# A change to a kernel

A Trainium2 kernel in raw Bass. Each change is traced through the code before it is run; then its result is given, and at the end why.

## The inputs

The reference program's inputs, by name, type and shape:

~~~text
x: float32 [32, 64, 256]
ctx_2048: float32 [32, 64, 256]
L0_attn_w_q: float32 [256, 2048]
L0_attn_b_q: float32 [2048]
L0_attn_w_k: float32 [256, 2048]
L0_attn_b_k: float32 [2048]
L0_attn_w_v: float32 [256, 2048]
L0_attn_b_v: float32 [2048]
L0_attn_w_o: float32 [2048, 256]
L0_attn_b_o: float32 [256]
L0_xattn_w: float32 [256]
L0_xattn_u: float32 [256]
L0_ffn_gate_w: float32 [16, 256]
L0_ffn_expert_up_w: float32 [16, 352, 256]
L0_ffn_expert_down_w: float32 [16, 256, 176]
L0_ffn_shared_up_w: float32 [704, 256]
L0_ffn_shared_down_w: float32 [256, 352]
L1_attn_Wq: float32 [256, 256]
L1_attn_Wk: float32 [256, 256]
L1_attn_Wv: float32 [256, 256]
L1_attn_Wout: float32 [256, 256]
L1_attn_lambda_q1: float32 [8]
L1_attn_lambda_k1: float32 [8]
L1_attn_lambda_q2: float32 [8]
L1_attn_lambda_k2: float32 [8]
L1_attn_rms_weight: float32 [16]
L1_xattn_decay: float32 []
L1_xattn_W_in: float32 [256, 256]
L1_xattn_b_in: float32 [256]
L1_xattn_W_out: float32 [256, 256]
L1_xattn_b_out: float32 [256]
L1_xattn_gamma: float32 [256]
L1_xattn_beta: float32 [256]
L1_ffn_weight: float32 [256, 256]
L1_ffn_rram_variation: float32 [256, 256]
~~~

## The kernel

This version passes the check below. Parts that the changes do not touch are left out, as marked.

~~~python
import math
import numpy as np
import concourse.bass as bass
from concourse import mybir
from contextlib import ExitStack
BATCH, SEQ, DIM = 32, 64, 256
P = 128
KC = DIM // P
TOK = 256
NBLK = BATCH * SEQ // TOK
TC = TOK // P
BB = TOK // SEQ
# ... lines 13 to 20 left out
NEXP, IEXP = 16, 176
TOPK = 4
ROWS_X = BATCH * SEQ + P
XW = DIM + 16
LAST = NBLK - 1
HALF = IEXP // 2
NCH = BATCH * SEQ // P
NSH = 2 * NCH
NTILE = BATCH * SEQ * TOPK // P + NEXP
NSTEP = NSH + NTILE
# ... lines 31 to 42 left out
class Chain:
    def __init__(self, eng, sem, block, per_block, first=0):
        self.eng, self.sem, self.per, self.n = eng, sem, per_block, 0
        self.base = first + block * per_block
# ... lines 47 to 59 left out
def memory(nc, st):
# ... lines 61 to 86 left out
    end = place(G0, ("stat", [P, TC, 6]), ("mv", [P, TC, 2]), ("rstd", [P, TC]), ("half", [P, TC]),
# ... lines 88 to 91 left out
                ("csum", [P, NSEQ]), ("zero", [P, XW]), ("gate_w", [P, KC, NEXP]),
# ... lines 93 to 98 left out
                ("rowid", [P, TC, NEXP]), ("rtop", [P, TC, 8]), ("same", [P, TC, TOPK, NEXP]),
                ("slot", [P, NCH, TOPK], i32), ("share", [P, NCH, TOPK]), ("tab", [P, 2], i32), ("ids", [P, NCH], i32), ("fill_i", [P, NEXP], i32),
# ... lines 101 to 142 left out
def attention_and_wkv(nc, T, sem, x, ctx_ch, w_qkv, w_o, b_qkv, b_o, wkv_wu, ident_h, mask_h,
                      decay_h, gate_h, tri_h, base_h, jcol_h, ids_h, blank_h,
                      x_mid, ctx_sum, ctx_total, xn_t, xs, yt, x_sh):
# ... lines 146 to 156 left out
    (stat, mv, rstd, half, kstat, kmv, krstd, gstat, gmv, grstd, rowmax, rowsum, rowinv, wu, keep,
     time_w, total_w, csum, zero) = (
        T[n] for n in """stat mv rstd half kstat kmv krstd gstat gmv grstd rowmax rowsum rowinv wu
        keep time_w total_w csum zero""".split())
    (gate_w, tri16, base0, base, lg, r2, gpad, grep, gtop, gsel, gmask, epad, erep, etop, esel, cw,
     chosen, chosen16, rowid, rtop, same, slot, share, tab, tab_f, cnt_i, jcol, ids, fill_i) = (
        T[n] for n in """gate_w tri16 base0 base lg r2 gpad grep gtop gsel gmask epad erep etop esel
        cw chosen chosen16 rowid rtop same slot share tab tab_f cnt_i jcol ids fill_i""".split())
    expd = shifted
    E2V, E2, EV, E, A, A2 = range(6)
# ... lines 167 to 233 left out
    d_scat = sem("d_scat")
# ... lines 235 to 248 left out
    tab_ready = sem("tab_ready")
# ... lines 250 to 267 left out
    def sync(sp):
# ... lines 269 to 301 left out
        for dst, src in ((gate_w, gate_h), (tri16, tri_h), (base0, base_h), (jcol, jcol_h),
                         (ids, ids_h), (zero, blank_h)):
            sp.dma_start(dst.ap(), src).then_inc(d_gate, 16)
        body(0, False)
        for n in range(QKV_AT[2], len(PIECES)):
            weights(n)
        sp.wait_ge(d_gate, 16 * 6)
        sp.dma_start(xs[1 + NEXP * ROWS_X:1 + NEXP * ROWS_X + P, :], zero[:, :]).then_inc(d_zero, 16)
        wkv_load(0)
        body(1, False)
        sp.wait_ge(time_chain, TIME_STEPS)
        sp.dma_start(ctx_total.rearrange("(a b) -> a b", a=1), total_w[0:1, :]).then_inc(d_total, 16)
        def tokens_store(i):
            sp.wait_ge(g_copied, i + 1)
            sp.dma_start(xn_t[i], xgt[:, :, :].rearrange("p k t -> p (k t)")).then_inc(d_tok, 16)
        wkv_store(0)
        for i in range(2, NBLK):
            wkv_load(i - 1)
            body(i, i == LAST)
            tokens_store(i - 2)
            wkv_store(i - 1)
        wkv_load(LAST)
        return {"tokens_store": tokens_store, "wkv_store": wkv_store}
    def gpsimd(pool):
        pool.memset(probs[:, :, :], 0.0).then_inc(s_set, 1)
        pool.memset(half[:, :], -0.5).then_inc(s_set, 1)
        pool.memset(xg[:, :, :, :], 0.0).then_inc(s_set, 1)
        for t in (gpad, gsel, epad, esel):
            pool.memset(t.ap(), -1.0).then_inc(s_set, 1)
        pool.wait_ge(s_set, 7)
        def norm_rstd(i):
            pool.wait_ge(ln_var, i + 1)
            pool.tensor_tensor(rstd[:, :], mv[:, :, 1], half[:, :], ALU.pow).then_inc(ln_rstd, 1)
        def k_rstd(i):
            pool.wait_ge(kvar, i + 1)
            pool.tensor_tensor(krstd[:, :], kmv[:, :, 1], half[:, :], ALU.pow).then_inc(krs, 1)
        def scale_probs(n):
            pool.wait_ge(inv_done, n + 1)
            wait(pool, t_done, 2 * n)
            for s in range(2):
                r = slice(SEQ * s, SEQ * s + SEQ)
                pool.tensor_tensor(
                    probs[r, :, SEQ * s:SEQ * s + SEQ], expd[r, :, :],
                    rowinv[r, :].unsqueeze(2).broadcast_to([SEQ, TC * GH, SEQ]), ALU.mult
                ).then_inc(probs_ready, 1)
                pool.wait_ge(probs_ready, 2 * n + s + 1)
        def residual(i):
            pool.wait_ge(d_res, 16 * (i + 1))
            pool.tensor_tensor(xres[:, :, :], xres[:, :, :],
                               bo_row[:, :].unsqueeze(1).broadcast_to([P, TC, DIM]),
                               ALU.add).then_inc(res_ready, 1)
        def weigh(i):
            pool.wait_ge(args_ready, i + 1)
            pool.wait_ge(d_ctx, 16 * (i + 1))
            pool.tensor_tensor(top[:, :, 0:SEQ], vch[:, :, :],
                               time_w[:, :].unsqueeze(1).broadcast_to([P, NSEQ, SEQ]),
                               ALU.mult).then_inc(c_weighed, 1)
            pool.wait_ge(c_weighed, i + 1)
            ch = Chain(pool, c_chain, i, HALVINGS - 1)
            for n in range(1, HALVINGS):
                h = SEQ >> n
                ch(pool.tensor_tensor(top[:, :, 0:h], top[:, :, 0:h], top[:, :, h:2 * h], ALU.add))
            ch.end()
            wait(pool, d_csum, 16 * i)
            pool.tensor_tensor(csum[:, :].unsqueeze(2), top[:, :, 0:1], top[:, :, 1:2], ALU.add
                               ).then_inc(c_summed, 1)
# ... lines 368 to 374 stand in the diff
            if b == 0 and n == 0:
                pool.wait_ge(d_gate, 16 * 6)
            done = TC * TOPK * b + n
            if n == 0:
                pool.wait_ge(share_ready, b + 1)
            if k == 0:
                pool.tensor_copy(xg[:, b % 2, c, DIM:DIM + 1].bitcast(mybir.dt.int32),
                                 ids[:, TC * b + c:TC * b + c + 1]).then_inc(id_set, 1)
            pool.tensor_copy(xg[:, b % 2, c, DIM + 1:DIM + 2], share[:, TC * b + c, k:k + 1]
                             ).then_inc(id_set, 1)
            pool.wait_ge(id_set, done + done // TOPK + 2)
# ... lines 386 to 392 stand in the diff
            if not last:
                norm_rstd(i + 1)
            residual(i)
            for j in range(NGRP):
                b = i - 2 if j == NGRP - 1 else i - 3
                n = 2 * ((j + 1) % NGRP)
                if j < NGRP - 1 and b >= 0:
                    scatter(b, n)
                if not (last and j == NGRP - 1):
                    scale_probs(NGRP * i + j + 1)
                if j == 1 and not first:
                    weigh(i - 1)
                if j == NGRP - 1 and b >= 0:
                    scatter(b, n)
                if b >= 0:
                    scatter(b, n + 1)
            if not first:
                g_rstd(i - 1)
        norm_rstd(0)
        pool.wait_ge(d_const, 16 * 5)
        scale_probs(0)
        body(0, True, False)
# ... lines 415 to 421 stand in the diff
            wait(pe, k_copied, i - 1)
            for c in range(TC):
                for k in range(KC):
                    mm = nc.tensor.transpose(p_misc[:, k * TOK + c * P:k * TOK + c * P + P],
                                             xn[:, c, k * P:k * P + P], ident[:, :])
            mm.then_inc(xt_done, 1)
        def split3(out, l_hi, l_lo, r_hi, r_lo, start, stop):
            nc.tensor.matmul(out, l_hi, r_hi, start=start, stop=False, skip_group_check=True)
            nc.tensor.matmul(out, l_hi, r_lo, start=False, stop=False, skip_group_check=True)
            return nc.tensor.matmul(out, l_lo, r_hi, start=False, stop=stop, skip_group_check=True)
        def project_qk(n, g, hh):
            if hh < 2:
                wait(pe, v_copied, 2 * n - 1 + hh)
            else:
                pe.wait_ge(qk_copied, GH * n + hh - 1)
            for o in range(2):
                for k in range(KC):
                    cols = slice(hh * D0, hh * D0 + D0)
                    mm = split3(p_proj[hh % 2][:, o * TOK:o * TOK + TOK],
                                w_hi[:, g, o, k, cols], w_lo[:, g, o, k, cols],
                                xt_hi[:, k, :], xt_lo[:, k, :], k == 0, k == KC - 1)
            mm.then_inc(qk_done, 1)
        def project_v(n, g, c):
            pe.wait_ge(qk_copied, GH * n + 3 + c)
            for k in range(KC):
                cols = slice(c * P, c * P + P)
                mm = split3(p_proj[c][:, :], xt_hi[:, k, cols], xt_lo[:, k, cols],
                            w_hi[:, g, 2, k, :], w_lo[:, g, 2, k, :], k == 0, k == KC - 1)
            mm.then_inc(v_done, 1)
        def scores(n, par):
            pe.wait_ge(qk_copied, GH * (n + 1))
            wait(pe, shift_done, n)
            flat = p_score[:, :, :].rearrange("p a b -> p (a b)")
            nc.tensor.matmul(flat, ident16[:, :], mask16[:, :], start=True, stop=False,
                             skip_group_check=True)
            for c in range(TC):
                for hh in range(GH):
                    for s in range(2):
                        t0 = c * P + s * SEQ
                        mm = nc.tensor.matmul(
                            p_score[SEQ * s:SEQ * s + SEQ, c * GH + hh, :],
                            qk[:, par, hh, 0, t0:t0 + SEQ], qk[:, par, hh, 1, t0:t0 + SEQ],
                            start=False, stop=True, skip_group_check=True)
            mm.then_inc(scores_done, 1)
        def transpose_probs(n):
            pe.wait_ge(probs_ready, 2 * n + 2)
            wait(pe, pt_copied, 2 * n)
            for a in range(2):
                for e in range(GH // 2):
                    for c in range(TC):
                        mm = nc.tensor.transpose(p_pt[a][:, e * TC + c, :],
                                                 probs[:, c * GH + a * 2 + e, :], ident[:, :])
                mm.then_inc(t_done, 1)
        def mix_values(n, a, par):
            pe.wait_ge(pt_copied, 2 * n + a + 1)
            pe.wait_ge(v_copied, 2 * n + 2)
            wait(pe, at_split, 2 * n + a)
            for e in range(GH // 2):
                for c in range(TC):
                    hh = a * 2 + e
                    mm = nc.tensor.matmul(p_pv[:, e, c * P:c * P + P],
                                          v[:, par, c, hh * D0:hh * D0 + D0],
                                          pt[:, a, e * TC + c, :], start=True, stop=True)
# ... lines 485 to 548 left out
        def slot_(i, j, first, last):
# ... lines 550 to 553 left out
            if more:
                if nxt == 0:
                    pe.wait_ge(x_split, i + 2)
                if first and j < 2:
# ... lines 558 to 575 left out
            if j == 0 and not first:
                k_transpose(i - 1, i + 1)
            if first:
# ... lines 579 to 581 left out
            if more:
                if first and j < 2:
# ... lines 584 to 586 left out
            if j == 3 and not first:
                y_transpose(i - 1, i + 1 if last else i + 2)
            project_out(m, i, j, 1)
        def body(i, first, last):
            for j in range(NGRP):
                slot_(i, j, first, last)
# ... lines 593 to 612 left out
    def scalar(act):
# ... lines 614 to 617 left out
        def x_hi(i):
            act.wait_ge(xt_done, i + 1)
            wait(act, v_done, 2 * NGRP * i)
            nc.scalar.activation(xt_hi[:, :, :].rearrange("p a b -> p (a b)"), p_misc[:, :],
                                 ACT.Copy).then_inc(xt_hi_done, 1)
# ... lines 623 to 664 left out
        def body(i, first, last):
            for j in range(NGRP):
# ... lines 667 to 683 left out
                if j == 0 and not first:
                    wkv_k(i - 1)
                attn_hi(m, j, 1)
                if first and j < NGRP - 1:
                    for n in range(SPLIT[j], SPLIT[j + 1]):
                        weights_hi(n)
                if j == 1 and not first:
                    wkv_exp(i - 1)
                if j == 1 and not last:
                    x_hi(i + 1)
        act.wait_ge(d_ident, 16)
        nc.scalar.activation(ident16[:, :], ident[:, :], ACT.Copy).then_inc(s_const16, 1)
        x_hi(0)
# ... lines 697 to 711 left out
        act.dma_start(yt.rearrange("(p r) d -> p r d", p=P),
                      zero[:, 0:DIM].unsqueeze(1).broadcast_to([P, ROWS_X // P, DIM])
                      ).then_inc(d_zero, 16)
        act.dma_start(x_sh[0:P, :], zero[:, 0:DIM]).then_inc(d_zero, 16)
# ... lines 716 to 719 left out
    def vector(dve):
# ... lines 721 to 748 left out
        def x_lo(i):
            dve.wait_ge(xt_hi_done, i + 1)
            nc.vector.tensor_tensor(xt_lo[:, :, :].rearrange("p a b -> p (a b)"), p_misc[:, :],
                                    xt_hi[:, :, :].rearrange("p a b -> p (a b)").bitcast(f32),
                                    ALU.subtract).then_inc(x_split, 1)
# ... lines 754 to 897 left out
        def g_apply(b):
            dve.wait_ge(g_rs, b + 1)
            wait(dve, d_scat, 16 * TC * TOPK * (b - 1))
# ... lines 901 to 959 left out
        def g_slots(b):
# ... lines 961 to 975 left out
            nc.vector.tensor_copy(slot[:, TC * b:TC * b + TC, :], rtop[:, :, 0:TOPK]
                                  ).then_inc(slots_ready, 1)
            assert ch.n == 27
        def g_share(b):
            ch = Chain(dve, g_chain, b, G_STEPS)
            ch.n = 27
            full = [P, TC, TOPK, NEXP]
            ch(nc.vector.tensor_tensor(same[:, :, :, :], rowid[:, :, :].unsqueeze(2).broadcast_to(full),
                                       rtop[:, :, 0:TOPK].unsqueeze(3).broadcast_to(full),
# ... lines 985 to 990 left out
        def tables():
# ... lines 992 to 1010 left out
            ch(nc.vector.scalar_tensor_tensor(t_of, e_of, float(ROWS_X), t_of, ALU.mult, ALU.add))
            nc.vector.tensor_copy(fill_i[:, :], base[:, :]).then_inc(tab_ready, 1)
            nc.vector.tensor_scalar(tab[:, 0:1], t_of, float(1 + NEXP * ROWS_X), None, ALU.min
                                    ).then_inc(tab_ready, 1)
            nc.vector.tensor_scalar(tab[:, 1:2], e_of, float(NEXP - 1), None, ALU.min
                                    ).then_inc(tab_ready, 1)
# ... lines 1017 to 1027 left out
        def body(i, first, last):
            for j in range(NGRP):
# ... lines 1030 to 1033 left out
                if j == 0:
                    if not first:
# ... lines 1036 to 1048 left out
                if j == 1 and not first:
# ... lines 1050 to 1052 left out
                if j == 3 and not first:
                    wkv_y(i - 1)
                if j == 2 and not first:
# ... lines 1056 to 1060 left out
                if first and j < NGRP - 1:
                    for n in range(SPLIT[j], SPLIT[j + 1]):
                        weights_lo(n)
                if j == 2 and not first:
                    wkv_mix(i - 1)
                if j == 1 and not last:
                    x_lo(i + 1)
                if j == 1 and i >= 2:
                    g_top(i - 2)
                if j == 3 and not first:
# ... lines 1071 to 1073 left out
                if first and j == NGRP - 1:
# ... lines 1075 to 1079 left out
        x_lo(0)
# ... lines 1081 to 1102 left out
    seen = dict(d_tok=d_tok, d_mid=d_mid, d_scat=d_scat, tab_ready=tab_ready, wo_done=wo_done,
                k_copied=k_copied, d_csum=d_csum, d_total=d_total, yt_done=yt_done,
                scores_done=scores_done, share_ready=share_ready, c_summed=c_summed,
                w_hi_done=w_hi_done, w_lo_done=w_lo_done, ln_chain=ln_chain, k_chain=k_chain,
                sm_chain=sm_chain, time_chain=time_chain, s_set=s_set, keep_exp=keep_exp,
                d_const=d_const, ln_var=ln_var, kvar=kvar, g_var=g_var, ln_rstd=ln_rstd, krs=krs,
                g_rs=g_rs, d_zero=d_zero)
    return {"sync": sync, "gpsimd": gpsimd, "tensor": tensor, "scalar": scalar, "vector": vector}, seen
def experts(nc, T, sem, A, xn_t, x_mid, xs, yt, x_sh, w_up, w_down):
    f32, f32r = mybir.dt.float32, mybir.dt.float32r
    ALU, ACT = mybir.AluOpType, mybir.ActivationFunctionType
    (sh_hi, sh_lo, sh_dn, up_hi, up_lo, down, e_stage, xe, et_hi, et_lo, act_e, act_t, y_sb, x2e, ident,
     tab, fill_i, zero) = (T[n] for n in """sh_hi sh_lo sh_dn up_hi up_lo down e_stage xe et_hi et_lo act_e act_t y_sb
     x2e ident tab fill_i zero""".split())
    bank = T["banks"]
    p_gu = bank[0:2]
    p_y, p_xt, p_at = bank[2], bank[3], bank[4]
    at_view = p_at[0:HALF, 0:2 * P]
    d_w = [sem(f"d_w{n}") for n in range(NSTG_E)]
    d_e = [sem(f"d_e{n}") for n in range(NDE)]
    d_x2e = [sem(f"d_x2e{n}") for n in range(2)]
    d_sh = [sem(f"d_sh{n}") for n in range(2)]
    d_y = [sem(f"d_y{n}") for n in range(2)]
    d_pad = sem("d_pad")
    up_hi_done, up_lo_done = A["w_hi_done"], A["w_lo_done"]
    et_done = sem("et_done")
    et_hi_done = sem("et_hi_done")
    et_split = sem("et_split")
    up_done = sem("up_done")
    tanh_done = sem("tanh_done")
    lift_done = sem("lift_done")
    act_ready = sem("act_ready")
    at_done = sem("at_done")
    at_copied = sem("at_copied")
    low_done = sem("low_done")
    sh_ready = sem("sh_ready")
    y_out = sem("y_out")
    gone = dict(d_y=d_y, d_sh=d_sh, y_out=y_out)
    def source(s):
        return s // 2 if s < NSH else NCH + s - NSH
    def expert_slot(w):
        return (sh_hi[:, w], sh_lo[:, w]) if w < 2 else (up_hi[:, w - 2], up_lo[:, w - 2])
    def outputs_read(s):
        return s // 2 if s < NSH else NCH + s - NSH
    def sync(sp, tail):
        def weights(w):
            if w >= NSTG_E:
                sp.wait_ge(up_lo_done, A_PIECES + w - NSTG_E + 1)
            e = w - 2
            sp.dma_start(e_stage[:, w % NSTG_E, :], w_up[:, e]).then_inc(d_w[w % NSTG_E], 16)
            sp.dma_start(down[:, e], w_down[:, e]).then_inc(d_w[w % NSTG_E], 16)
        def stage(w):
            sp.dma_start(e_stage[:, w, :], w_up[:, w + NEXP]).then_inc(d_w[w], 16)
        def lower(w):
            sp.dma_start(sh_dn[:, w], w_down[:, w + NEXP]).then_inc(d_w[w], 16)
        def tokens(ch):
            b, c = ch // TC, ch % TC
            sp.wait_ge(A["d_tok"], 16 * (b + 1))
            wait(sp, et_split, ch - NDE + 1)
            sp.dma_start(xe[:, ch % NXE, 0:DIM].rearrange("p (k t) -> p k t", k=KC),
                         xn_t[b].rearrange("p (k t) -> p k t", k=KC)[:, :, c * P:c * P + P]
                         ).then_inc(d_e[ch % NDE], 16)
        def rows(r):
            q = NCH + r
# ... lines 1167 to 1181 stand in the diff
            sp.dma_start(x2e[:, ch % 2, :], x_mid[ch * P:ch * P + P, :]).then_inc(d_x2e[ch % 2], 16)
        def store_shared(ch):
            sp.wait_ge(sh_ready, ch + 1)
            sp.dma_start(x_sh[P + ch * P:2 * P + ch * P, :], x2e[:, ch % 2, :]).then_inc(d_sh[ch % 2], 16)
        sp.wait_ge(A["scores_done"], NGRP * NBLK)
        stage(0)
        stage(1)
        sp.wait_ge(A["wo_done"], 2 * NGRP * NBLK)
        tokens(0)
        lower(0)
        lower(1)
        tokens(1)
        residual(0)
        residual(1)
        weights(2)
        tokens(2)
        weights(3)
        tokens(3)
        for s in range(NSTEP + 4):
            if s < NSH and s % 2 == 0:
                if 4 + s // 2 < NEXP + 2:
                    weights(4 + s // 2)
                if s >= 4:
                    residual(s // 2)
            if s == 1:
                tail["tokens_store"](LAST - 1)
            if s == 8:
                tail["wkv_store"](LAST)
            if s == 11:
                tail["tokens_store"](LAST)
            if s < NSH and s % 2 == 1:
                ch = (s - 1) // 2
                if ch + 4 < NCH:
# ... lines 1215 to 1228 stand in the diff
                    rows(r + 3)
                tail["constants"](r)
    def tensor(pe, tail):
        experts_of = {}
        def split3(out, l_hi, l_lo, r_hi, r_lo, start, stop):
            nc.tensor.matmul(out, l_hi, r_hi, start=start, stop=False, skip_group_check=True)
            nc.tensor.matmul(out, l_hi, r_lo, start=False, stop=False, skip_group_check=True)
            return nc.tensor.matmul(out, l_lo, r_hi, start=False, stop=stop, skip_group_check=True)
        def turn(q):
            pe.wait_ge(d_e[q % NDE], 16 * (q // NDE + 1))
            wait(pe, et_split, q)
            for k in range(KC):
                mm = nc.tensor.transpose(p_xt[:, k * P:k * P + P], xe[:, q % NXE, k * P:k * P + P],
                                         ident[:, :])
            mm.then_inc(et_done, 1)
        def up(s):
            q = source(s)
            pe.wait_ge(et_split, q + 1)
            wait(pe, act_ready, s - 1)
            if s < NSH:
                if s < 2:
                    pe.wait_ge(up_lo_done, A_PIECES + s + 1)
                w_hi, w_lo = sh_hi[:, s % 2], sh_lo[:, s % 2]
            else:
                r = s - NSH
                if r < NEXP:
                    pe.wait_ge(up_lo_done, A_PIECES + r + 3)
                if r == 0:
                    pe.wait_ge(A["tab_ready"], 3)
                e = experts_of[r] = pe.value_load(tab[r:r + 1, 1:2], min_val=0, max_val=NEXP - 1)
                w_hi, w_lo = (t[:, bass.ds(e, 1)].rearrange("p a k d -> p (a k) d") for t in (up_hi, up_lo))
            for k in range(KC):
                mm = split3(p_gu[s % 2][:, 0:2 * IEXP], et_hi[:, q % 2, k * P:k * P + P],
                            et_lo[:, q % 2, k * P:k * P + P], w_hi[:, k, :], w_lo[:, k, :],
                            k == 0, k == KC - 1)
            mm.then_inc(up_done, 1)
        def turn_act(s):
            pe.wait_ge(act_ready, s + 1)
            wait(pe, at_copied, s)
            for h in range(2):
                mm = nc.tensor.transpose(p_at[0:HALF, h * P:h * P + P],
                                         act_e[:, s % 2, h * HALF:h * HALF + HALF], ident[:, :])
            mm.then_inc(at_done, 1)
        def low(s):
            pe.wait_ge(at_copied, s + 1)
            if s < NSH:
                first, last = s % 2 == 0, s % 2 == 1
                if first:
                    wait(pe, sh_ready, s // 2)
                w = sh_dn[:, s % 2]
            else:
                first = last = True
                pe.wait_ge(sh_ready, NCH)
                wait(pe, y_out, s - NSH)
                w = down[:, bass.ds(experts_of[s - NSH], 1)].rearrange("p a h d -> p (a h) d")
            for h in range(2):
                mm = nc.tensor.matmul(p_y[:, 0:DIM], act_t[:, s % 2, h * P:h * P + P], w[:, h, :],
                                      start=first and h == 0, stop=last and h == 1)
            mm.then_inc(low_done, 1)
        tail["g_transpose"](LAST - 1)
# ... lines 1289 to 1307 stand in the diff
                tail["rank"](LAST - 1, NBLK)
            if s == 6:
                tail["y_transpose"](LAST, NBLK)
            if s == 8:
                tail["g_transpose"](LAST)
            if s == 9:
                tail["gate"](LAST)
            if s == 12:
                tail["rank"](LAST, NBLK)
            tail["sums"](s - NSH)
    def scalar(act, tail):
        def weights_hi(w):
            act.wait_ge(d_w[w % NSTG_E], 32 * (w // NSTG_E + 1))
            nc.scalar.activation(expert_slot(w)[0].rearrange("p k d -> p (k d)"),
                                 e_stage[:, w % NSTG_E, :], ACT.Copy).then_inc(up_hi_done, 1)
        def x_hi(q):
            if q < NCH:
                act.wait_ge(d_e[q % NDE], 16 * (q // NDE + 1))
                src = xe[:, q % NXE, 0:DIM]
                wait(act, up_done, 2 * (q - 1))
            else:
                act.wait_ge(et_done, q - NCH + 1)
                src = p_xt[:, 0:KC * P]
                act.wait_ge(up_done, 2 * min(q - 1, NCH) + max(q - 1 - NCH, 0))
            nc.scalar.activation(et_hi[:, q % 2, :], src, ACT.Copy).then_inc(et_hi_done, 1)
        def tanh(s):
            act.wait_ge(up_done, s + 1)
            wait(act, at_done, s - 1)
            nc.scalar.activation(act_e[:, s % 2, :], p_gu[s % 2][:, 0:IEXP], ACT.Tanh, scale=0.5
                                 ).then_inc(tanh_done, 1)
        def at_copy(s):
            act.wait_ge(at_done, s + 1)
            wait(act, low_done, s - 1)
            nc.scalar.activation(act_t[:, s % 2, :], at_view, ACT.Copy).then_inc(at_copied, 1)
        tail["g_copy"](LAST - 1)
        tail["g_exp"](LAST - 1)
        tail["wkv_k"](LAST)
        weights_hi(0)
# ... lines 1346 to 1360 stand in the diff
            if s == 2:
                tail["wkv_exp"](LAST)
            if s == 8:
                tail["g_copy"](LAST)
            if s == 10:
                tail["g_exp"](LAST)
            tail["constants"](s - NSH)
    def vector(dve, tail):
        def weights_lo(w):
            dve.wait_ge(up_hi_done, A_PIECES + w + 1)
            hi, lo = expert_slot(w)
            nc.vector.tensor_tensor(lo.rearrange("p k d -> p (k d)"), e_stage[:, w % NSTG_E, :],
                                    hi.rearrange("p k d -> p (k d)").bitcast(f32), ALU.subtract
                                    ).then_inc(up_lo_done, 1)
        def x_lo(q):
            dve.wait_ge(et_hi_done, q + 1)
            src = xe[:, q % NXE, 0:DIM] if q < NCH else p_xt[:, 0:KC * P]
            nc.vector.tensor_tensor(et_lo[:, q % 2, :], src, et_hi[:, q % 2, :].bitcast(f32),
                                    ALU.subtract).then_inc(et_split, 1)
        def lift(s):
            dve.wait_ge(tanh_done, s + 1)
            a, gu = act_e[:, s % 2, :], p_gu[s % 2]
            nc.vector.scalar_tensor_tensor(a, a, 1.0, gu[:, 0:IEXP], ALU.add, ALU.mult
                                           ).then_inc(lift_done, 1)
            dve.wait_ge(lift_done, s + 1)
            nc.vector.tensor_tensor(a, gu[:, IEXP:2 * IEXP], a, ALU.mult).then_inc(act_ready, 1)
        def take(s):
            if s < NSH:
                ch = s // 2
                dve.wait_ge(low_done, s + 1)
                dve.wait_ge(d_x2e[ch % 2], 16 * (ch // 2 + 1))
                nc.vector.scalar_tensor_tensor(x2e[:, ch % 2, :], p_y[:, 0:DIM], 0.5, x2e[:, ch % 2, :],
                                               ALU.mult, ALU.add).then_inc(sh_ready, 1)
            else:
                r = s - NSH
                dve.wait_ge(low_done, s + 1)
                wait(dve, d_y[r % 2], 16 * ((r - NYS) // 2 + 1))
                nc.vector.tensor_scalar(y_sb[:, r % NYS, :], p_y[:, 0:DIM],
                                        xe[:, (NCH + r) % NXE, DIM + 1:DIM + 2], None, ALU.mult
                                        ).then_inc(y_out, 1)
        tail["k_stats"](LAST)
        tail["g_soft"](LAST - 1)
        tail["k_apply"](LAST, NBLK)
        weights_lo(0)
# ... lines 1405 to 1421 stand in the diff
            if s == 2:
                tail["g_top"](LAST - 1)
            if s == 3:
                tail["wkv_scan"](LAST)
            if s == 4:
                tail["g_slots"](LAST - 1)
                tail["g_share"](LAST - 1)
                tail["wkv_mix"](LAST)
            if s == 5:
                tail["wkv_y"](LAST)
            if s == 7:
                tail["wkv_add"](LAST)
                tail["g_stats"](LAST)
            if s == 8:
                tail["g_apply"](LAST)
            if s == 10:
                tail["g_soft"](LAST)
            if s == 11:
                tail["g_top"](LAST)
            if s == 13:
                tail["g_slots"](LAST)
                tail["g_share"](LAST)
                tail["tables"]()
            tail["constants"](s - NSH)
    def gpsimd(pool, tail):
        tail["k_rstd"](LAST)
        for n in range(2, 4):
            tail["scatter"](LAST - 2, n)
        tail["weigh"](LAST)
        for n in range(4, 8):
            tail["scatter"](LAST - 2, n)
        for n in range(3):
            tail["scatter"](LAST - 1, n)
# ... lines 1455 to 1462 stand in the diff
            if r == 0:
                pool.wait_ge(A["d_zero"], 16 * 3)
                for n in range(2):
                    pool.wait_ge(d_sh[n], 16 * (NCH // 2))
            wait(pool, d_y[r % 2], 16 * (r // 2))
            pool.indirect_dma_start(
                out=(x_sh, yt)[r % 2],
                out_offset=bass.IndirectOffsetOnAxis(
                    ap=xe[:, (NCH + r) % NXE, DIM:DIM + 1].bitcast(mybir.dt.int32), axis=0),
                in_=y_sb[:, r % NYS, :], in_offset=None, compute_op=ALU.add).then_inc(d_y[r % 2], 16)
        for r in range(NTILE):
            store(r)
    return {"sync": sync, "gpsimd": gpsimd, "tensor": tensor, "scalar": scalar, "vector": vector}, gone
def layer1(nc, T, sem, A, E, ctx_sum, ctx_total, summary, x_sh, yt, w_in, b_in, w_out, b_out, w_qk, w_v,
           w_wo, lambdas, rms_col, gamma, beta, w_ffn, rope_h, bd_mask_h, circ_h, mask_h, out):
    f32, bf16 = mybir.dt.float32, mybir.dt.bfloat16
    ALU, ACT, AX = mybir.AluOpType, mybir.ActivationFunctionType, mybir.AxisListType
    sh_blk = x_sh[P:, :].rearrange("(i c p) d -> i p c d", c=TC, p=P)
    out_blk = out.rearrange("(i c p) d -> i p c d", c=TC, p=P)
    yt_blk = yt[P:, :].rearrange("(i c p) d -> i p c d", c=TC, p=P)
    sum_blk = summary.rearrange("(i c s) d -> i s c d", c=TC, s=2)
    (qk_w, v_w, wo_w, ffn_w, ident, ident16, mask1, rope_t, rope_q, bd_mask, circ, gamma_r, beta_r, lam, lam_s,
     neg_lam, rms_c, half1, sum_b, sum_t, sum_rows, wq_a, wq_b, wq_r) = (
        T[n] for n in """qk_w v_w wo_w ffn_w ident ident16 mask1 rope_t rope_q bd_mask circ gamma_r beta_r lam
        lam_s neg_lam rms_c half1 sum_b sum_t sum_rows wq_a wq_b wq_r""".split())
    sum_w, sum_cols = (T["sum_w0"], T["sum_w1"]), (T["sum_c0"], T["sum_c1"])
    (x3, x4, n1, att, xt1, att_t, bc, ob, rope, zn, xq, xq_t, k_bd, ex, et, k_st, yg, q_bd, v_bd, osc, d,
     sq, xa, hi_q) = (T[n] for n in """x3 x4 n1 att xt1 att_t bc ob rope zn xq xq_t k_bd ex et k_st yg q_bd v_bd osc
     d sq xa hi_q""".split())
    nstat, nmv, nrs, nbias, nmx, rs, rin, ss, ssr, keep1 = (
        T[n] for n in "nstat nmv nrs nbias nmx rs rin ss ssr keep1".split())
    bank = T["banks"]
    p_s, p_e, p_o = bank[0:2], bank[2:4], bank[5:7]
    p_a, p_b = bank[4], bank[7]
    p_sum, p_cols = bank[7], bank[6]
    names = """d_proj d_sum proj_done rows_t cols_ready rows_ready d_bc d_out x3_ready n1_ready a_done
        a_read b_done b_read qk_ready kbd_ready s_done mx_ready p_exp e_done e_read0 e_read1 pv_done os_ready
        d_ready abs_done ss_ready ssr_ready att_ready z_norm z_sum y_norm y_sum xq_ready lnv4
        lnr4 p_chain""".split()
    S = {n: sem("z_" + n) for n in names}
    d_x3 = [sem(f"z_d_x3{n}") for n in range(2)]
    d_yg = [sem(f"z_d_yg{n}") for n in range(2)]
    VAR = {1: (A["ln_var"], NBLK), 2: (A["kvar"], NBLK), 3: (A["g_var"], NBLK), 4: (S["lnv4"], 0)}
    RSTD = {1: (A["ln_rstd"], NBLK), 2: (A["krs"], NBLK), 3: (A["g_rs"], NBLK), 4: (S["lnr4"], 0)}
    NCONST = 13
    NX3 = 5
    NPROJ = 7
    UT = [(u // 4, u // 2 % 2, u % 2) for u in range(NUNIT)]
    PA, PB = {}, {}
    for b in range(NBLK):
        for n in ("t1", "val", "qk0", "qk1", "qk2", "qk3"):
            PA[n, b] = len(PA)
    for t in range(NBLK + 3):
        for n, off in (("wout", 2), ("circ", 1), ("xqt", 3), ("ffn", 3), ("at", 1)):
            if 0 <= t - off < NBLK:
                PB[n, t - off] = len(PB)
    def blocks(*b):
        return all(0 <= n < NBLK for n in b)
    def units(g):
        return 0 <= g < NBLK * NUNIT
    def sync_constants(sp):
        def constants(r):
# ... lines 1525 to 1687 left out
    def tensor(pe):
        def tenant(which, name, b):
            done, read, at = (("a_done", "a_read", PA[name, b]) if which == "a"
                              else ("b_done", "b_read", PB[name, b]))
            wait(pe, S[read], at)
            return S[done]
        def turn(p, src):
            for c in range(TC):
                for k in range(KC):
                    mm = nc.tensor.transpose(p[:, k * TOK + c * P:k * TOK + c * P + P],
                                             src[:, c, k * P:k * P + P], ident[:, :])
            return mm
        def t1(b):
            pe.wait_ge(S["n1_ready"], b + 1)
            done = tenant("a", "t1", b)
            turn(p_a, n1).then_inc(done, 1)
# ... lines 1704 to 1710 left out
        def qk(b, n):
            m, which = n // 2, n % 2
            done = tenant("a", f"qk{n}", b)
# ... lines 1714 to 1718 left out
            mm.then_inc(done, 1)
# ... lines 1720 to 1738 left out
        def pv(g):
# ... lines 1740 to 1746 left out
            for q in range(4):
                h = 4 * (2 * m + hf) + q
                for s in range(2):
                    rows = slice(SEQ * s, SEQ * s + SEQ)
                    mm = nc.tensor.matmul(p_o[c][rows, h * 32:h * 32 + 32],
# ... lines 1752 to 1754 left out
        def mix(b):
            pe.wait_ge(S["d_ready"], 2 * (b + 1))
            done = tenant("b", "circ", b)
# ... lines 1758 to 1760 left out
            mm.then_inc(done, 1)
        def attn_t(b):
            pe.wait_ge(S["att_ready"], b + 1)
            done = tenant("b", "at", b)
            turn(p_b, att).then_inc(done, 1)
        def wout(b):
            pe.wait_ge(S["b_read"], PB["at", b] + 1)
            done = tenant("b", "wout", b)
# ... lines 1769 to 1773 left out
            mm.then_inc(done, 1)
        def xq_transpose(b):
            pe.wait_ge(S["xq_ready"], b + 1)
            done = tenant("b", "xqt", b)
# ... lines 1778 to 1782 left out
            mm.then_inc(done, 1)
        def ffn(b):
            pe.wait_ge(S["b_read"], PB["xqt", b] + 1)
            done = tenant("b", "ffn", b)
# ... lines 1787 to 1792 left out
            mm.then_inc(done, 1)
# ... lines 1794 to 1826 left out
    def scalar(act):
# ... lines 1828 to 1876 left out
        def at_copy(b):
            act.wait_ge(S["b_done"], PB["at", b] + 1)
            wait(act, S["b_done"], PB["wout", b - 1] + 1 if b else 0)
            nc.scalar.activation(att_t[:, :, :].rearrange("p a b -> p (a b)"), p_b[:, :], ACT.Copy
                                 ).then_inc(S["b_read"], 1)
# ... lines 1882 to 1886 left out
        for t in range(-1, NBLK + 3):
            for u in range(NUNIT):
# ... lines 1889 to 1893 left out
                if u == 0 and blocks(t - 2):
                    at_copy(t - 2)
# ... lines 1896 to 1949 left out
    def vector(dve):
# ... lines 1951 to 1968 left out
        def rope_qk(b, n):
# ... lines 1970 to 1987 left out
            for hf in range(2):
                for s in range(2):
                    rows, to = slice(SEQ * hf, SEQ * hf + SEQ), slice(SEQ * s, SEQ * s + SEQ)
# ... lines 1991 to 1993 left out
                    ins = nc.vector.tensor_tensor(o_ap, r[rows, 0, :, s, :], r[rows, 1, :, s, :], ALU.add)
# ... lines 1995 to 2120 left out
def lay_out(inputs):
# ... lines 2122 to 2141 left out
    def rows(w):
        return w.reshape(KC, P, -1).transpose(1, 0, 2)
# ... lines 2144 to 2150 left out
    put("gate", rows(f["L0_ffn_gate_w"].T))
    tri = np.concatenate([np.triu(np.ones((P, P), np.float32), 1), np.ones((P, P), np.float32)], axis=1)
    put("tri", tri.astype(bf16))
    put("base", np.tile((np.arange(NEXP) * ROWS_X + 1).astype(np.float32), (P, 1)))
# ... lines 2155 to 2161 left out
    put("w_qk", np.stack([rows(a) for a in qk], axis=1))
    put("w_v", rows(f["L1_attn_Wv"]))
    put("w_wo", rows(f["L1_attn_Wout"]))
# ... lines 2165 to 2168 left out
    put("w_ffn", np.stack([rows(f["L1_ffn_weight"].T), rows(f["L1_ffn_rram_variation"].T)], axis=1))
# ... lines 2170 to 2182 left out
    put("w_in", rows(f["L1_xattn_W_in"].T))
    put("b_in", f["L1_xattn_b_in"])
    put("w_out", rows(f["L1_xattn_W_out"].T))
    put("b_out", f["L1_xattn_b_out"])
    return out
def kernel(**inputs):
# ... lines 2189 to 2196 left out
    x_sh = nc.dram_tensor("x_sh", (ROWS_X, DIM), f32).ap()
    xn_t = nc.dram_tensor("xn_t", (NBLK, P, KC * TOK), f32).ap()
    xs = nc.dram_tensor("xs", (1 + NEXP * ROWS_X + P, XW), f32).ap()
    yt = nc.dram_tensor("yt", (ROWS_X, DIM), f32).ap()
# ... lines 2201 to 2204 left out
    with ExitStack() as st:
# ... lines 2206 to 2208 left out
        attend, a = attention_and_wkv(nc, T, sem, *[ap[n] for n in A_INS], x_mid, ctx_sum, ctx_total,
                                      xn_t, xs, yt, x_sh)
        moe, e = experts(nc, T, sem, a, xn_t, x_mid, xs, yt, x_sh, ap["w_up"], ap["w_down"])
# ... lines 2212 to 2241 left out
~~~

## The check

Each version is built for the chip and then run in the instruction-level simulator with its race detector on. The run must end, and the outputs must be finite and agree with the reference within bounds. A version can fail by a data race, a semaphore race, a deadlock, NaN or inf, wrong values, a read of memory that it has not written, or a refusal by the build. The simulator fills memory that was never written with NaN and refuses most reads of bytes that still belong to an earlier tile.

## Change 1, to the kernel above

~~~diff
--- before.py
+++ after.py
@@ -368,7 +368,9 @@
         def g_rstd(i):
             pool.wait_ge(g_var, i + 1)
             pool.tensor_tensor(grstd[:, :], gmv[:, :, 1], half[:, :], ALU.pow).then_inc(g_rs, 1)
-        def scatter(b, n):
+        def scattered(b, n):
+            pool.wait_ge(d_scat, 16 * (TC * TOPK * b + n + 1))
+        def scatter(b, n, landed=True):
             c, k = n // TOPK, n % TOPK
             if n == 0:
                 pool.wait_ge(slots_ready, b + 1)
@@ -386,7 +388,8 @@
             pool.indirect_dma_start(
                 out=xs, out_offset=bass.IndirectOffsetOnAxis(ap=slot[:, TC * b + c, k:k + 1], axis=0),
                 in_=xg[:, b % 2, c, :], in_offset=None).then_inc(d_scat, 16)
-            pool.wait_ge(d_scat, 16 * (done + 1))
+            if landed:
+                scattered(b, n)
         def body(i, first, last):
             if not first:
                 k_rstd(i - 1)
@@ -415,7 +418,8 @@
         body(1, False, False)
         for i in range(2, NBLK):
             body(i, False, i == LAST)
-        return {"k_rstd": k_rstd, "weigh": weigh, "g_rstd": g_rstd, "scatter": scatter}
+        return {"k_rstd": k_rstd, "weigh": weigh, "g_rstd": g_rstd, "scatter": scatter,
+                "scattered": scattered}
     def tensor(pe):
         def x_transpose(i):
             pe.wait_ge(ln_done, i + 1)
@@ -1167,15 +1171,11 @@
             wait(sp, et_split, q - NDE + 1)
             wait(sp, d_y[r % 2], 16 * ((r - NXE) // 2 + 1))
             if r == 0:
+                sp.wait_ge(A["tab_ready"], 3)
                 sp.wait_ge(d_pad, 16 * NEXP)
                 sp.wait_ge(A["d_scat"], 16 * NBLK * TC * TOPK)
             first = sp.value_load(tab[r:r + 1, 0:1], min_val=0, max_val=NEXP * ROWS_X + 1)
             sp.dma_start(xe[:, q % NXE, :], xs[bass.ds(first, P), :]).then_inc(d_e[q % NDE], 16)
-        def pad(e):
-            if e == 0:
-                sp.wait_ge(A["tab_ready"], 3)
-            first = sp.value_load(fill_i[0:1, e:e + 1], min_val=0, max_val=NEXP * ROWS_X + 1 - P)
-            sp.dma_start(xs[bass.ds(first, P), :], zero[:, :]).then_inc(d_pad, 16)
         def residual(ch):
             wait(sp, d_sh[ch % 2], 16 * (ch // 2))
             sp.wait_ge(A["d_mid"], 16 * (ch // TC + 1))
@@ -1215,14 +1215,10 @@
                     tokens(ch + 4)
                 if ch >= 1:
                     store_shared(ch - 1)
-            if NSH - 14 <= s < NSH:
-                for e in ((0, 1) if s == NSH - 14 else (2, 3) if s == NSH - 13 else (s - NSH + 16,)):
-                    pad(e)
-            if s == NSH:
-                rows(0)
+            if NSH - 2 <= s <= NSH:
+                rows(s - NSH + 2)
+            if s == NSH + 2:
                 store_shared(NCH - 1)
-                rows(1)
-                rows(2)
             if s >= NSH:
                 r = s - NSH
                 if r + 3 < NTILE:
@@ -1289,19 +1285,13 @@
         tail["gate"](LAST - 1)
         tail["k_transpose"](LAST, NBLK)
         for s in range(NSTEP + 2):
-            if s == NSH:
-                turn_act(NSH - 1)
-                low(NSH - 2)
-                low(NSH - 1)
-                turn(source(NSH))
-                turn(source(NSH + 1))
             if s < NSTEP:
                 up(s)
-            if NSH + 2 <= s + 2 < NSTEP:
+            if NSH <= s + 2 < NSTEP:
                 turn(source(s + 2))
-            if 1 <= s < NSTEP + 1 and s != NSH:
+            if 1 <= s < NSTEP + 1:
                 turn_act(s - 1)
-            if s >= 2 and s not in (NSH, NSH + 1):
+            if s >= 2:
                 low(s - 2)
             if s == 3:
                 pe.wait_ge(A["k_copied"], NBLK)
@@ -1346,15 +1336,11 @@
         x_hi(0)
         weights_hi(1)
         for s in range(NSTEP + 1):
-            if s == NSH:
-                at_copy(NSH - 1)
-                x_hi(source(NSH))
-                x_hi(source(NSH + 1))
             if s < NSTEP:
                 tanh(s)
-            if s + 2 < NSTEP and (s >= NSH or s + 2 < NSH and s % 2 == 0):
+            if s + 2 < NSTEP and (s + 2 >= NSH or s % 2 == 0):
                 x_hi(source(s + 2))
-            if s >= 1 and s != NSH:
+            if s >= 1:
                 at_copy(s - 1)
             if s < NSH and s % 2 == 0:
                 weights_hi(2 + s // 2)
@@ -1405,17 +1391,13 @@
         x_lo(0)
         weights_lo(1)
         for s in range(NSTEP + 2):
-            if s == NSH:
-                take(NSH - 1)
-                x_lo(source(NSH))
-                x_lo(source(NSH + 1))
             if s < NSTEP:
                 lift(s)
-            if s + 2 < NSTEP and (s >= NSH or s + 2 < NSH and s % 2 == 0):
+            if s + 2 < NSTEP and (s + 2 >= NSH or s % 2 == 0):
                 x_lo(source(s + 2))
             if s < NSH and s % 2 == 0:
                 weights_lo(2 + s // 2)
-            if s >= 2 and (s - 2 >= NSH or s % 2 == 1 and s != NSH + 1):
+            if s >= 2 and (s - 2 >= NSH or s % 2 == 1):
                 take(s - 2)
             if s == 1:
                 tail["wkv_args"](LAST)
@@ -1455,8 +1437,17 @@
         tail["g_rstd"](LAST)
         for n in range(3, 8):
             tail["scatter"](LAST - 1, n)
+        def pad(e):
+            if e == 0:
+                pool.wait_ge(A["tab_ready"], 3)
+            first = pool.value_load(fill_i[0:1, e:e + 1], min_val=0, max_val=NEXP * ROWS_X + 1 - P)
+            pool.dma_start(xs[bass.ds(first, P), :], zero[:, :]).then_inc(d_pad, 16)
         for n in range(8):
-            tail["scatter"](LAST, n)
+            tail["scatter"](LAST, n, landed=n == 0)
+            if n:
+                for e in range(NEXP * (n - 1) // 7, NEXP * n // 7):
+                    pad(e)
+                tail["scattered"](LAST, n)
         tail["constants"]()
         def store(r):
             pool.wait_ge(y_out, r + 1)
~~~

### Trace

1. The diff, in order.
 - Pool `scatter`: the trailing `d_scat` wait moves into `scattered(b, n)`, with `landed=True` as default. It is exported in the returned dict.
 - Sync `rows`: `tab_ready` wait of 3 added for r == 0; sync `pad` removed.
 - Sync loop: pads from s = NSH-14 removed. `rows(0..2)` now come at s = NSH-2, NSH-1, NSH, and `store_shared(NCH - 1)` moves to s = NSH+2.
 - Tensor loop: the drain block at s == NSH is removed; `turn(source(s + 2))` now starts at s = NSH-2, and `turn_act` and `low` lose their exceptions.
 - Scalar and vector loops: the same drain is removed, so `x_hi`/`x_lo` of sources 16 and 17 move to s = 30 and 31, and `at_copy`/`take` become regular.
 - Pool in experts: `pad` is added, interleaved with `scatter(LAST, 1..7)`. Buffers: `xs`, `zero`, `fill_i`; semaphore `d_pad`.

2. Constants: NBLK = 32*64/256 = 8, TC = 2, NCH = 16, NSH = 32, NTILE = 8192/128 + 16 = 80, NSTEP = 112, LAST = 7. `source(30)` = `source(31)` = 15, `source(32)` = 16, `source(33)` = 17.

3. Does the split of the scatter wait lose cover for `xg`? The old wait was `16 * (done + 1)` with done = 8b + n; the new one is `16 * (TC * TOPK * b + n + 1)`, the same number. In the last block n = 0 waits inside `scatter`. For n = 1..7 `tail["scattered"](LAST, n)` runs before the next `scatter`, which rewrites `xg[..., DIM + 1]`. The pads between touch only `fill_i`, `zero` and `xs`. The rewrite therefore stays behind the earlier read.

4. Pads per n: n = 1 gives range(0, 2), n = 2 gives range(2, 4), n = 7 gives range(13, 16); 16 in total, so `d_pad` reaches 256 = `16 * NEXP`, which `rows(0)` awaits. `fill_i` is written by the vector `tensor_copy(fill_i, base)` that raises `tab_ready`; pad(0) waits for 3. `zero` was loaded under `d_gate`, which Pool awaited at 16*6 in `scatter(0, 0)`. A plain DMA from Pool is a legal issue; the Trainium skill's DMA page places it on SWDGE, and only the full count means that data landed, which is what sync awaits.

5. Can a pad and a scatter in flight touch the same rows of `xs`? `fill_i` holds `base` in `tables`, after `g_slots(LAST)`. The base constant is `NEXP` regions of 2176 rows starting at 1, and a full expert of 2048 rows leaves 128, exactly one pad. The lines that advance `base` are left out; on the names, pads start past the last used row. Nothing printed shows an overlap.

6. Can Pool hang in pad(0)? It needs `tables()`, at s = 13 on vector, and through it `rank` at s = 12 on PE. The printed lines of neither need `scatter(LAST, 1)`. Pool goes on.

7. Sync near the boundary, in printed order inside one trip:
 - s = 29: ch = 14, no tokens, `store_shared(13)`.
 - s = 30: `residual(15)`, then `rows(0)`.
 - s = 31: ch = 15, no tokens, `store_shared(14)`, then `rows(1)`.
 - s = 32: `rows(2)`, `rows(3)`.
 `residual(15)` waits `d_sh[1]` at 16*7 = 112; odd stores 1, 3, ..., 13 number seven and are issued by s = 29. `rows(0)` then waits for tables, pads and 1024 on `d_scat`, which step 6 lets arrive.

8. PE near the boundary, with the new conditions:
 - s = 30: `up(30)`, `turn(16)`, `turn_act(29)`, `low(28)`.
 - s = 31: `up(31)`, `turn(17)`, `turn_act(30)`, `low(29)`.
 - s = 32: `up(32)`, `turn(18)`, `turn_act(31)`, `low(30)`.
 `turn(16)` waits `d_e[16 % NDE]` for the load by `rows(0)`. Sync issued that at s = 30 after `residual(15)`, and needs nothing that PE issues later: `store_shared(13)` wanted `sh_ready` 14, from `take(27)`, from `low(27)` at PE s = 29, where no turn stands (31 is below NSH). So PE passes s = 30.

9. Does `turn(17)` get its data? It runs `pe.wait_ge(d_e[q % NDE], 16 * (q // NDE + 1))` with q = 17. The count on that semaphore includes q = 17 itself whatever NDE is, since each q adds 16 to `d_e[q % NDE]` once. The only load with q = 17 is `rows(1)`, q = NCH + 1. Sync issues it at s = 31, after `store_shared(14)`.

10. What does `store_shared(14)` need? `sp.wait_ge(sh_ready, 15)`. In the shared phase `sh_ready` rises only in `take`, called on odd s as `take(s - 2)`: take(1) at s = 3 is the first, take(27) at s = 29 the fourteenth, take(29) at s = 31 the fifteenth. `take(29)` waits `low_done` at 30. `low` raises `low_done` once per call, so 30 is reached by `low(29)`, in PE trip s = 31, behind `turn(17)` on the PE stream.

11. Is there an escape? A wait that PE meets in its stream stops what follows: the skill's TensorE page allows only LDWEIGHTS to be pulled ahead of matmuls, while MATMULs stay in program order. A reordered `low(29)` is excluded also because it needs `act_t` for s = 29 and follows the blocked transposes. Sync is one stream with `store_shared(14)` before `rows(1)`. The ring is: `turn(17)` awaits `rows(1)`; `rows(1)` stands behind `store_shared(14)`; that awaits `take(29)`; that awaits `low(29)`; that stands behind `turn(17)`. No number in it depends on timing or on the hidden NDE or NXE.

12. The old order avoided the ring: the removed block issued `low(30)` and `low(31)` before `turn(16)` and `turn(17)`, so every shared `take` could finish before any routed load was awaited.

13. Remaining places, briefly. `store_shared(15)` now follows `rows(4)` at s = 33, and `store(0)` on Pool waits for that store; whether `rows(4)` needs `d_y` depends on NXE, whose line is left out. `x_hi(16)` at s = 30 waits `up_done` at 2*15 = 30, and `x_hi(17)` waits 2*16 = 32, both reachable from earlier PE trips but for the ring. `et_hi[16 % 2]` is last read by source 14, whose `up(29)` gives 30, so that bound suffices.

14. Weighing: the ring of steps 9 to 11 is closed on every schedule and is met at s = 31; the possible NXE matter comes later. Data values up to there are those of ordered code. The forecast is that sync and PE stop for ever around `store_shared(14)` and `turn(17)`, with the other engines stalling behind them.

Verdict before the run: it deadlocks (chance of passing: 3 in 100).

### Result

The version deadlocked.

~~~text
DeadlockException: Deadlock detected!
simulate(): machine quiescent with 6 timeline(s) still parked — deadlock:
  Core 0: DVE waits for ACT, ACT waits for PE, PE waits for SP, SP waits for DVE.
  Core 0: DVE is stuck at I-20756 (TensorTensor, kernel.py:1364): et_hi_done (Sem192) is 17 and must be >= 18. ACT I-16513 (Activation, kernel.py:1322) would add 1, but comes 1 instruction after I-16512, where ACT is stuck; 78 more instructions would add to it.
  Core 0: ACT is stuck at I-16512 (EventSemaphore, just before kernel.py:1322): et_done (Sem191) is 1 and must be >= 2. PE I-8917 (Matmult, kernel.py:1237) would add 1, but comes 2 instructions after I-8915, where PE is stuck; 78 more instructions would add to it.
  Core 0: PE is stuck at I-8915 (EventSemaphore, just before kernel.py:1237): d_e1 (Sem181) is 64 and must be >= 80. SP I-553 (DMACopy, kernel.py:1178) would add 16, but comes 5 instructions after I-538, where SP is stuck; 19 more instructions would add to it.
  Core 0: SP is stuck at I-538 (DMACopy, kernel.py:1185): sh_ready (Sem201) is 14 and must be >= 15. DVE I-20759 (TensorScalarPtr, kernel.py:1378) would add 1, but comes 2 instructions after I-20756, where DVE is stuck; 1 more instruction would add to it.
  Core 0: PL is stuck at I-2939 (EventSemaphore, just before kernel.py:1459): y_out (Sem202) is 0 and must be >= 1. DVE I-20782 (TensorScalarPtr, kernel.py:1384) would add 1, but comes 14 instructions after I-20756, where DVE is stuck; 79 more instructions would add to it.
~~~

## Trying a fix

Steps 9 to 11 found this ring: PE needs `d_e1` at 80 from `rows(1)`, while SP waits for `sh_ready` 15 in `store_shared(14)`; DVE's `x_lo(17)` also precedes `take(29)`. A repair must issue `rows(1)` before that store, which keeps the undrained compute order.

~~~diff
--- before.py
+++ after.py
@@ -1216,6 +1216,9 @@
                 if ch >= 1:
                     store_shared(ch - 1)
-            if NSH - 2 <= s <= NSH:
-                rows(s - NSH + 2)
+            if s == NSH - 2:
+                rows(0)
+                rows(1)
+            if s == NSH:
+                rows(2)
             if s == NSH + 2:
                 store_shared(NCH - 1)
~~~

`rows(1)` needs only `et_split` 14, from an earlier trip, so `turn(17)`, `x_lo(17)`, `low(29)` and `take(29)` can follow and release `store_shared(14)`. `rows(2)` and `rows(3)` still precede `turn(18)` and `turn(19)`, whose trips lead to `take(31)`. The remaining risk is `store_shared(15)` after `rows(4)`: a hidden `NXE` of 4 would close another ring, but the two-way `d_y` waits make 6 or more likely. Later counts are unchanged. Chance of passing: 87 in 100.

The patched version passed the check.

The run confirms that issuing `rows(1)` ahead of `store_shared(14)` cures the fault and keeps the prefetch and the undrained order; no chip ran the patched version. "`rows(1)` needs only `et_split` 14" is too narrow: it also follows all waits of `rows(0)`, and its `d_y` wait depends on `NXE`. The forecast's `NXE` was a guess at a left-out line; the pass excludes 4. "A repair must issue `rows(1)` before that store" is too strong: in trip s = 31, `low(29)` ahead of `turn(17)` on PE together with `take(29)` ahead of `x_lo(17)` on DVE would also open the ring (not run), since `low(29)` and `take(29)` need nothing from that load.

## Why change 1 failed

The rule is that an in-order stream blocked at a wait holds back everything after it. It comes from the code and the message; the Trainium skill gives strict FIFO for ScalarE and VectorE and program-order MATMULs. Before the change `turn(17)` and `x_lo(17)` ran in the drain at s == NSH, after `low(29)` and `take(29)`, so the store could finish first. A chip would hang as well (not run).

The trace in hindsight. The forecast was right, and steps 9 to 11 decided it. The trace closed the ring through `low(29)`; the message closes it through `x_lo(17)` on DVE. Both edges are in the code, and the trace did not follow the second.

Step 13 is false in "both reachable from earlier PE trips but for the ring": the `up_done` value 32 for `x_hi(17)` comes from `up(31)` in trip s = 31 itself, before `turn(17)`, so the ring does not stop it; `et_done` does.

Step 11 gives one reason that does not hold: `act_t` for s = 29 comes from `turn_act(29)` and `at_copy(29)` in trips s = 30, ahead of `turn(17)` and `x_hi(17)`, so it is ready. Program order on PE alone keeps `low(29)` back.

Pool parked at `y_out` confirms step 6: it got past every pad. Step 5 rested on left-out lines, as did the `NXE` doubt in step 13; the patched version keeps `rows(4)` before `store_shared(15)` and ends, settling that doubt in the simulator.

To carry over. When a consumer's wait for a load moves earlier in its stream, as when a drain between two phases is removed, check that no wait ahead of that load on its own queue needs work that the consumers have queued behind their wait for the load.
